# A change to a kernel

A Trainium2 kernel in raw Bass. Each change is traced through the code before it is run; then its result is given, and at the end why.

## The inputs

From the reference program:

~~~python
kernel_name = 'mk_xattn_ffn_d2_seqx_r4_24dd04'
~~~

The reference program's inputs, by name, type and shape:

~~~text
x: float32 [16, 256, 256]
ctx_1024: float32 [16, 120, 256]
fside_BxSxS2_0: float32 [16, 256, 120]
mask_BxS2_bf1: bool [16, 120]
L0_xattn_Wq: float32 [1024, 256]
L0_xattn_Wkv: float32 [2048, 256]
L0_xattn_Wout: float32 [256, 1024]
L0_xattn_b_out: float32 [256]
L0_ffn_Wg: float32 [8, 256]
L0_ffn_W1: float32 [8, 512, 256]
L0_ffn_W2: float32 [8, 256, 512]
L0_ffn_W3: float32 [8, 512, 256]
L1_xattn_Wq: float32 [256, 256]
L1_xattn_bq: float32 [256]
L1_xattn_Wk: float32 [256, 256]
L1_xattn_bk: float32 [256]
L1_xattn_Wv: float32 [256, 256]
L1_xattn_bv: float32 [256]
L1_xattn_beta_risk: float32 []
L1_xattn_beta_prio: float32 []
L1_xattn_beta_impl: float32 []
L1_ffn_weight: float32 [256, 256]
L1_ffn_aux_weight1: float32 [256, 256]
L1_ffn_aux_weight2: float32 [256, 256]
L1_ffn_bias: float32 [256]
~~~

## The kernel

This version passes the check below. Parts that the changes do not touch are left out, as marked.

~~~python
from contextlib import ExitStack
import concourse.bass as bass
from concourse import mybir
ALU = mybir.AluOpType
ACT = mybir.ActivationFunctionType
AX = mybir.AxisListType
F32 = mybir.dt.float32
F32R = mybir.dt.float32r
I32 = mybir.dt.int32
U32 = mybir.dt.uint32
U8 = mybir.dt.uint8
BF16 = mybir.dt.bfloat16
P = 128
B, S, D = 16, 256, 256
J = 120
H, DH = 16, 64
INNER = H * DH
TT = S // P
KD = D // P
# ... lines 20 to 22 left out
NT = B * TT
E, CAP, HID = 8, 512, 512
# ... lines 25 to 56 left out
def first_attention(nc, io, x1_dram, xn1_dram, ident, scores):
    with ExitStack() as ctx:
        def sb(name, shape, dt=F32):
            return ctx.enter_context(nc.sbuf_tensor("a_" + name, shape, dt))
        def ps(name):
            return ctx.enter_context(nc.psum_tensor("ap_" + name, [P, 512], F32))
        def sem(name):
            return ctx.enter_context(nc.semaphore("a_" + name))
# ... lines 65 to 79 left out
        bias = sb("bias", [P, B, J], BF16)
# ... lines 81 to 88 left out
        negmax = [sb(f"negmax{n}", [P, 2, TT * 2]) for n in range(2)]
# ... lines 90 to 106 left out
        w_in = [sem(f"w_in{n}") for n in range(2)]
        wk_in, small_in = sem("wk_in"), sem("small_in")
        w_hi, w_lo = sem("w_hi"), sem("w_lo")
# ... lines 110 to 125 left out
        exped, summed, inverted, normed = sem("exped"), sem("summed"), sem("inverted"), sem("normed")
# ... lines 127 to 157 left out
        def _(sp):
# ... lines 159 to 197 left out
        def _(pe):
            def mm3(out_ap, lhs, rhs, start, stop):
                (lh, ll), (rh, rl) = lhs, rhs
                nc.tensor.matmul(out_ap, lh, rh, start=start, stop=False)
                nc.tensor.matmul(out_ap, lh, rl, start=False, stop=False)
                return nc.tensor.matmul(out_ap, ll, rh, start=False, stop=stop)
            def job(beta, g, n):
# ... lines 205 to 211 left out
                bank, p = job_bank(g, n), b.par
# ... lines 213 to 218 left out
                elif kind == "v":
# ... lines 220 to 225 left out
                    for k in range(KD):
                        cols = slice(part * 512, part * 512 + 512)
# ... lines 228 to 239 left out
                elif kind == "q":
# ... lines 241 to 246 left out
                    for m in range(2):
                        mi = 2 * part + m
                        cols = slice(mi * P, mi * P + P)
# ... lines 250 to 252 left out
                elif kind == "y":
# ... lines 254 to 258 left out
                    for t in range(TT):
                        rows = slice(t * P, (t + 1) * P)
# ... lines 261 to 276 left out
            def sim(b, g):
# ... lines 278 to 282 left out
                for t in range(TT):
                    for hh in range(2):
                        for odd in range(2):
                            m, rows = 2 * g + hh, slice(DH * odd, DH * odd + DH)
# ... lines 287 to 302 left out
            def values(b, g):
# ... lines 304 to 307 left out
                for odd in range(2):
# ... lines 309 to 312 left out
                    for hh in range(2):
                        h = HG * g + 2 * hh + odd
                        cols = slice(h * DH, h * DH + DH)
# ... lines 316 to 331 left out
        def _(act):
# ... lines 333 to 340 left out
            def job(beta, g, n):
# ... lines 342 to 345 left out
                bank, p = job_bank(g, n), b.par
# ... lines 347 to 410 left out
        def _(pool):
# ... lines 412 to 417 left out
            def shift(b, g):
                n = nth(b, g)
                for odd in range(2):
                    pool.wait_ge(maxed, 2 * n + odd + 1)
                    ap = prob[g % 4][:, odd, :, :]
                    nc.gpsimd.tensor_tensor(ap, ap, negmax[g % 2][:, odd, :].unsqueeze(2).to_broadcast([P, TT * 2, J]),
                                            ALU.add).then_inc(shifted, 1)
            def normalise(b, g):
                n = nth(b, g)
                pool.wait_ge(inverted, n + 1)
                for odd in range(2):
                    ap = prob[g % 4][:, odd, :, :]
                    nc.gpsimd.tensor_tensor(ap, ap, rden[g % 2][:, odd, :].unsqueeze(2).to_broadcast([P, TT * 2, J]),
                                            ALU.mult).then_inc(normed, 1)
# ... lines 432 to 447 left out
        def _(dve):
            def lower(out_ap, whole, hi, signal):
                return nc.vector.tensor_tensor(out_ap, whole, hi.bitcast(F32), ALU.subtract).then_inc(signal, 1)
            def statistics(which, b, src):
# ... lines 452 to 460 left out
                nc.vector.tensor_scalar(var[which][:, :], mv[which][:, :, 1], EPS, None, ALU.add).then_inc(var_done[which], 1)
# ... lines 462 to 475 left out
            nc.vector.tensor_scalar(bias[:, :, :].rearrange("p b j -> p (b j)"), mask8[:, :], -NEG, NEG, ALU.mult, ALU.add).then_inc(bias_set, 1)
            dve.wait_ge(x_in[0], 16)
            statistics(0, Batch(0, 0), xin[0])
            for n, (w, s) in enumerate(((wq, 0), (wv, 1), (wo, 0))):
                dve.wait_ge(w_hi, n + 1)
# ... lines 481 to 486 left out
            dve.wait_ge(small_in, 32)
            def job(beta, g, n):
# ... lines 489 to 492 left out
                bank, p = job_bank(g, n), b.par
# ... lines 494 to 497 left out
                elif kind == "v":
                    dve.wait_ge(v_hi, 2 * b.n + part + 1)
                    cols = slice(part * 512, part * 512 + 512)
                    lower(vl[p][:, cols], bank[0:J, :], vh[p][:, cols], out["v"])
                elif kind == "y":
# ... lines 503 to 506 left out
                    nc.vector.tensor_tensor(x1[p][:, :, :], bank[:, :].rearrange("p (t c) -> p t c", t=TT),
                                            xres[p][:, :, :], ALU.add).then_inc(out["y"], 1)
                    dve.wait_ge(out["y"], b.n + 1)
                    nc.vector.tensor_tensor(x1[p][:, :, :], x1[p][:, :, :],
                                            bout[:, :].unsqueeze(1).to_broadcast([P, TT, D]), ALU.add).then_inc(x1_done, 1)
                    dve.wait_ge(x1_done, b.n + 1)
                    statistics(1, b, x1[p])
                else:
                    dve.wait_ge(made["gate"], b.n + 1)
                    nc.vector.tensor_copy(scores[:, :, bass.ds(TT * b.n, TT)].rearrange("p e t -> p t e"),
                                          bank[:, 0:TT * E].rearrange("p (t e) -> p t e", t=TT)).then_inc(out["gate"], 1)
            def add_bias(b, g):
# ... lines 519 to 521 left out
                for odd in range(2):
# ... lines 523 to 525 left out
                    nc.vector.tensor_tensor(prob[g % 4][:, odd, :, :], sim_ps[odd][:, 0:4 * J].rearrange("p (a j) -> p a j", j=J),
                                            bias[:, bass.ds(b.n, 1), :].to_broadcast([P, 4, J]), ALU.add).then_inc(biased, 1)
# ... lines 528 to 535 left out
            def sums(b, g):
                n = nth(b, g)
                dve.wait_ge(exped, 2 * n + 2)
                if b.at_least(1) or g >= 1:
                    dve.wait_ge(normed, 2 * n)
                nc.vector.tensor_reduce(den[g % 2][:, :, :], prob[g % 4][:, :, :, :], AX.X, ALU.add).then_inc(summed, 1)
# ... lines 542 to 549 left out
            def out_rest(b, g):
                n = nth(b, g)
                for odd in range(2):
                    dve.wait_ge(o_hi, 2 * n + odd + 1)
                    rows = slice(DH * odd, DH * odd + DH)
                    lower(otl[rows, 2 * g:2 * g + 2, :].rearrange("p a b -> p (a b)"), pv_ps[odd][0:DH, :],
                          oth[rows, 2 * g:2 * g + 2, :].rearrange("p a b -> p (a b)"), o_lo)
            def block_of(beta):
                for g in range(GROUPS):
# ... lines 559 to 581 left out
                        if c.at_least(2):
                            split_context(c)
                    if g == 3 and d.real():
                        if d.at_least(2):
                            dve.wait_ge(xn1_stored[d.par], 16 * d.turn)
# ... lines 587 to 594 stand in the diff
        def ps(name):
            return ctx.enter_context(nc.psum_tensor("rp_" + name, [P, 512], F32))
        def sem(name):
            return ctx.enter_context(nc.semaphore("r_" + name))
        wide = [P, E, NT]
# ... lines 600 to 640 left out
        u = sb("u", [P, KD])
        s0 = sb("s0", [P, 1])
        ctxt = [sb(f"ctxt{n}", [P, KD, J]) for n in range(2)]
        cnt_ps = [ps("cnt0"), ps("cnt1")]
        sum_ps = ps("sum")
# ... lines 646 to 652 stand in the diff
        over_set, counted, limits_set = sem("over_set"), sem("counted"), sem("limits_set")
        step_done, ranked = sem("step_done"), sem("ranked")
        max_set, max_all, grown_set = sem("max_set"), sem("max_all"), sem("grown_set")
        onehot, gathered, slot_set = sem("onehot"), sem("gathered"), sem("slot_set")
        slots_stored = sem("slots_stored")
# ... lines 658 to 660 left out
        block = ctx.enter_context(nc.Block())
        @block.sync
        def _(sp):
            for dst, name in ((wq_n, "wq1"), (wk_n, "wk1"), (wv_t, "wv1t"), (w_t, "ffwt"), (a1_n, "ffa1"), (a2_n, "ffa2")):
                sp.dma_start(dst[:, :, :], io[name]).then_inc(w_in, 16)
            sp.dma_start(bq[:, :], io["bq"]).then_inc(w_in, 16)
            sp.dma_start(bk[:, :], io["bk"]).then_inc(w_in, 16)
# ... lines 668 to 673 stand in the diff
                    sp.dma_start(ctxt[c][:, :, :], io["ctxt"][2 * i + c]).then_inc(ctx_in[c], 16)
# ... lines 675 to 680 stand in the diff
            pool.memset(onesf[:, :], 1.0).then_inc(ones_set, 1)
            pool.memset(tri[:, :], 0.0).then_inc(zero_tri, 1)
            pool.wait_ge(zero_tri, 1)
            pool.affine_select(out=tri[:, :], in_=tri[:, :], compare_op=ALU.is_gt, fill=1.0, base=0,
                               pattern=[[-1, P]], channel_multiplier=1).then_inc(tri_set, 1)
# ... lines 686 to 693 left out
            pool.wait_ge(consts, 1)
            pool.memset(keep[:, :, 0:1], 0.0).then_inc(consts, 1)
            pool.wait_ge(iota_set, 2)
            nc.gpsimd.tensor_copy(values_of[:, :, :], iota[:, :].unsqueeze(2).to_broadcast([P, 32, NT])).then_inc(consts, 1)
            nc.gpsimd.tensor_copy(tile_no[:, :], iota[:, :]).then_inc(consts, 1)
# ... lines 699 to 704 stand in the diff
            def fold(out_cols, pairs, signal=True):
                nonlocal folds
                if folds:
                    pe.wait_ge(fold_read, folds)
# ... lines 709 to 713 left out
            def cols(t):
                return slice(t * P, (t + 1) * P)
            def fold_squares(n):
                lhs, rhs = ((wk_n, wq_n), (a1_n, w_t), (wa_t, a2_n))[n]
                fold(None, [(fold_ps[:, m * D:(m + 1) * D], [(lhs[:, k, cols(m)], rhs[:, k, :]) for k in range(KD)]) for m in range(KD)])
            def fold_columns():
                pe.wait_ge(bc_set, 1)
                fold(None, [(fold_ps[:, m:m + 1], [(wq_n[:, k, cols(m)], bk[:, k:k + 1]) for k in range(KD)]) for m in range(KD)]
                     + [(fold_ps[:, 2 + m:3 + m], [(wk_n[:, k, cols(m)], bq[:, k:k + 1]) for k in range(KD)]) for m in range(KD)]
# ... lines 723 to 726 left out
            def second_keys(i, c):
                pe.wait_ge(ctx_in[c], 16 * (i + 1))
                if not (isinstance(i, int) and i == 0):
                    pe.wait_ge(m_read, 2 * i + (c - 1))
                for m in range(KD):
                    for k in range(KD):
                        nc.tensor.matmul(m_ps[c][:, m * J:(m + 1) * J], gt[:, k, cols(m)], ctxt[c][:, k, :],
# ... lines 734 to 737 left out
            def second_values(i, c):
                if not (isinstance(i, int) and i == 0):
# ... lines 740 to 744 left out
            for h in range(2):
                last = nc.tensor.transpose(sum_ps[:, h * P:(h + 1) * P],
                                           scores[:, 4 * h:4 * h + 4, :].rearrange("p e t -> p (e t)"), ident[:, :])
# ... lines 748 to 751 left out
            pe.wait_ge(w_in, 16 * 9)
# ... lines 753 to 777 left out
            for h in range(2):
                last = nc.tensor.transpose(fold_ps[:, h * P:(h + 1) * P], limits[:, h, :].bitcast(F32), ident[:, :])
# ... lines 780 to 800 left out
        def _(act):
            act.wait_ge(w_in, 16 * 9)
            nc.scalar.copy(bqb[:, :, :], bq[:, :].unsqueeze(2).to_broadcast([P, KD, P])).then_inc(bc_set, 1)
            for n, dst in enumerate((gt, wa_t, ffn_w)):
                act.wait_ge(folded, n + 1)
                nc.scalar.copy(dst[:, :, :].rearrange("p a b -> p (a b)"), fold_ps[:, :]).then_inc(fold_read, 1)
            act.wait_ge(folded, 4)
            nc.scalar.copy(w2b[:, :, :], fold_ps[:, 2:4].unsqueeze(2).to_broadcast([P, KD, P])).then_inc(bc_set, 1)
            nc.scalar.copy(u[:, :], fold_ps[:, 0:2]).then_inc(bc_set, 1)
            nc.scalar.mul(s0[:, :], fold_ps[:, 4:5], D ** -0.5).then_inc(bc_set, 1)
            act.wait_ge(bc_set, 4)
            def read(i, c):
                act.wait_ge(m_made, 2 * i + (c + 1))
                b = 2 * i + c
                for m in range(KD):
                    nc.scalar.activation(keys_m[:, bass.ds(KD * b + m, 1), :].rearrange("p a j -> p (a j)"), m_ps[c][:, m * J:(m + 1) * J], ACT.Identity, bias=u[:, m:m + 1])
                nc.scalar.activation(keys_bias[:, bass.ds(b, 1), :].rearrange("p a j -> p (a j)"), m_ps[c][:, 2 * J:3 * J], ACT.Identity, scale=D ** -0.5,
                                     bias=s0[:, 0:1]).then_inc(m_read, 1)
                act.wait_ge(v_made, 2 * i + (c + 1))
                nc.scalar.copy(values[:, bass.ds(b, 1), :].rearrange("p a j -> p (a j)"), v_ps[c][0:J, 0:D]).then_inc(v_read, 1)
# ... lines 821 to 826 stand in the diff
        def _(dve):
            V = nc.vector
            done = [0]
            def then(ins):
# ... lines 831 to 838 left out
            def reach(n):
                dve.wait_ge(cand_set, n + 1)
                for h in range(2):
                    last = V.tensor_scalar(reached[:, h, :], turned[:, h, :], cand[:, h:h + 1].bitcast(F32), 0.0,
                                           ALU.is_ge, ALU.add, accum_out=count2[:, h:h + 1])
# ... lines 844 to 848 left out
            V.tensor_scalar(back[:, :], cnt_ps[0][:, 0:2], CAP - 0.5, float(1 << 31), ALU.is_lt, ALU.mult).then_inc(back_set, 1)
# ... lines 850 to 854 left out
            def one_bit(n, c):
# ... lines 856 to 861 left out
                V.scalar_tensor_tensor(out=back[:, :], in0=cnt_ps[c % 2][:, 0:2], scalar=CAP - 0.5, in1=now[:, :],
                                       op0=ALU.is_lt, op1=ALU.mult).then_inc(back_set, 1)
# ... lines 864 to 873 left out
            V.tensor_reduce(pmax[:, :], scores[:, :, :], AX.X, ALU.max).then_inc(max_set, 1)
            dve.wait_ge(counted, 33)
            least = fold_ps[:, 0:E * NT].rearrange("p (e t) -> p e t", e=E)
            V.tensor_tensor(over[:, :, :], scores[:, :, :], least, ALU.is_gt).then_inc(over_set, 1)
            V.tensor_tensor(equal[:, :, :], scores[:, :, :], least, ALU.is_equal).then_inc(over_set, 1)
# ... lines 879 to 893 left out
            V.tensor_tensor(chosen[:, :, :], rank[:, :, :], over[:, :, :], ALU.add).then_inc(over_set, 1)
            dve.wait_ge(max_all, 1)
            V.tensor_tensor(grown[:, :, :], scores[:, :, :], expert_max[:, :].unsqueeze(2).to_broadcast(wide),
                            ALU.subtract).then_inc(grown_set, 1)
            dve.wait_ge(counted, 36)
            up_to(place)
            then(V.tensor_tensor(place[:, :, :], place[:, :, :], chosen[:, :, :], ALU.mult))
            then(V.tensor_scalar(place[:, :, :], place[:, :, :], -1.0, None, ALU.add))
# ... lines 902 to 908 left out
            then(V.tensor_tensor(grown[:, :, :], grown[:, :, :], chosen[:, :, :], ALU.mult))
            V.tensor_reduce(gsum[:, :], grown[:, :, :], AX.X, ALU.add).then_inc(grown_set, 1)
            dve.wait_ge(counted, 37)
            then(V.tensor_copy(count[:, :], sum_ps[:, 0:E]))
            V.reciprocal(expert_inv[:, :], count[:, :])
# ... lines 914 to 917 left out
            for e in range(E):
# ... lines 919 to 924 left out
                then(V.tensor_tensor(C[e % 2][:, 0, :, :], C[e % 2][:, 1, :, :],
                                     tile_no[:, :].unsqueeze(1).to_broadcast([P, 16, NT]), ALU.mult))
                V.tensor_scalar(C[e % 2][:, 1, :, :], C[e % 2][:, 1, :, :], row_no[:, 0:1], None, ALU.mult).then_inc(onehot, 1)
# ... lines 928 to 931 left out
            V.scalar_tensor_tensor(out=slot[:, :, :], in0=slotf[:, :, 0, :], scalar=float(P), in1=slotf[:, :, 1, :],
                                   op0=ALU.mult, op1=ALU.add).then_inc(slot_set, 1)
def expert_loop(eng, body):
    for c in range(2):
        body(0, c)
    with eng.Fori(1, E // 2 - 1) as i:
        for c in range(2):
# ... lines 939 to 947 stand in the diff
        def ps(name):
# ... lines 949 to 957 stand in the diff
        xgh = sb("xgh", [P, KD, CAP], F32R)
        xgl = sb("xgl", [P, KD, CAP], F32R)
        prod = sb("prod", [P, D])
        gate = [sb(f"gate{n}", [P, QT]) for n in range(2)]
# ... lines 962 to 972 stand in the diff
        g_ps = [ps("g0"), ps("g1")]
# ... lines 974 to 983 stand in the diff
        block = ctx.enter_context(nc.Block())
        @block.sync
        def _(sp):
            sp.dma_start(slots[:, :, :], slots_dram.rearrange("e (p q) -> p e q", p=P)).then_inc(slots_in, 16)
# ... lines 988 to 998 stand in the diff
            def gather(i, c):
                e = 2 * i + c
# ... lines 1001 to 1025 stand in the diff
            def mm3(out_ap, lhs, rhs, start, stop):
                (lh, ll), (rh, rl) = lhs, rhs
                nc.tensor.matmul(out_ap, lh, rh, start=start, stop=False)
                nc.tensor.matmul(out_ap, lh, rl, start=False, stop=False)
                return nc.tensor.matmul(out_ap, ll, rh, start=False, stop=stop)
            def turn(i, c):
                e = 2 * i + c
                pe.wait_ge(x_in[c], 16 * QT * (i + 1))
                for k in range(KD):
                    if not (isinstance(e, int) and e == 0):
                        pe.wait_ge(t_lo, 2 * e - 1 + k)
                    for q in range(QT):
                        last = nc.tensor.transpose(t_ps[k][:, q * P:(q + 1) * P], xg[c][:, q, k * P:(k + 1) * P], ident[:, :])
                    last.then_inc(t_made, 1)
            def up(i, c):
# ... lines 1041 to 1068 stand in the diff
            def body(i, c):
                up(i, c)
                if c == 0:
# ... lines 1072 to 1087 stand in the diff
                    act.wait_ge(t_made, 2 * e + k + 1)
# ... lines 1089 to 1115 stand in the diff
                for n in range(2):
# ... lines 1117 to 1126 stand in the diff
            V.tensor_scalar(negmax[:, :], expert_max[:, :], -1.0, None, ALU.mult).then_inc(signs, 1)
            V.tensor_scalar(halfinv[:, :], expert_inv[:, :], 0.5, None, ALU.mult).then_inc(signs, 1)
            dve.wait_ge(small_in, 16)
            dve.wait_ge(signs, 2)
            def score(i, c):
                e = 2 * i + c
                dve.wait_ge(x_in[c], 16 * QT * (i + 1))
# ... lines 1134 to 1155 stand in the diff
                dve.wait_ge(exped, e + 1)
# ... lines 1157 to 1180 stand in the diff
    SC = D ** -0.5
    with ExitStack() as ctx:
        def sb(name, shape, dt=F32):
            return ctx.enter_context(nc.sbuf_tensor("l_" + name, shape, dt))
        def ps(name):
            return ctx.enter_context(nc.psum_tensor("lp_" + name, [P, 512], F32))
        sems = []
        def sem(name):
            sems.append(ctx.enter_context(nc.semaphore("l_" + name)))
            return sems[-1]
# ... lines 1191 to 1205 left out
        negmax = sb("negmax", [P, TT])
# ... lines 1207 to 1214 left out
        small_in = sem("small_in")
# ... lines 1216 to 1226 left out
        sim_made, att_done, max_done, exped, inverted = sem("sim_made"), sem("att_done"), sem("max_done"), sem("exped"), sem("inverted")
        pt_made, pt_out, pv_made, x3_done = sem("pt_made"), sem("pt_out"), sem("pv_made"), sem("x3_done")
        ff_made, pre_done, tanh_done, res_done = sem("ff_made"), sem("pre_done"), sem("tanh_done"), sem("res_done")
# ... lines 1230 to 1246 left out
        def _(sp):
            sp.dma_start(betas[:, :], io["betas"].unsqueeze(0).to_broadcast([P, 3])).then_inc(small_in, 16)
            sp.dma_start(bias_w[:, :], io["ffb"].unsqueeze(0).to_broadcast([P, D])).then_inc(small_in, 16)
# ... lines 1250 to 1256 left out
            def body(n):
                if n.real():
                    loads(n)
                b = n.shift(-5)
                if b.real():
                    sp.wait_ge(res_done, b.n + 1)
                    sp.dma_start(out_view[b.n], res[b.c % 2][:, :, :]).then_inc(stored[b.c % 2], 16)
# ... lines 1264 to 1267 left out
        def _(pe):
# ... lines 1269 to 1277 left out
            def scores(b):
# ... lines 1279 to 1286 left out
            def attention(b):
                pe.wait_ge(exped, b.n + 1)
# ... lines 1289 to 1310 left out
            def body(n):
                if n.shift(-2).real():
                    scores(n.shift(-2))
                if n.shift(-3).real():
                    attention(n.shift(-3))
                if n.shift(-5).real():
                    feed(n.shift(-5))
                if n.shift(-4).real():
                    transposes(1, n.shift(-4))
                if n.shift(-1).real():
                    transposes(0, n.shift(-1))
                if n.shift(-3).real():
                    mix(n.shift(-3))
            loop(pe, body, LAGS)
        @block.scalar
        def _(act):
            act.wait_ge(coef_set, 2)
            def sides(b):
# ... lines 1329 to 1331 left out
                nc.scalar.mul(sided[b.c % 2][:, :, :], side[b.c % 2][:, :, :], coef[:, 0:1]).then_inc(sided_a, 1)
            def xt_copy(which, b):
# ... lines 1334 to 1336 left out
                nc.scalar.copy(xt[which][:, :, :].rearrange(flat), xt_ps[which][:, :]).then_inc(xt_out[which], 1)
            def exps(b):
# ... lines 1339 to 1341 left out
                for t in range(TT):
                    last = nc.scalar.activation(att[b.c % 2][:, t, :], att[b.c % 2][:, t, :], ACT.Exp, bias=negmax[:, t:t + 1],
                                                accum_out=den[:, t:t + 1])
                last.then_inc(exped, 1)
            def pt_copy(b):
# ... lines 1347 to 1349 left out
                nc.scalar.copy(pt[:, :], pt_ps[0:J, 0:S]).then_inc(pt_out, 1)
            def tanh(b):
                act.wait_ge(pre_done, b.n + 1)
                nc.scalar.activation(pre[:, :, :], pre[:, :, :], ACT.Tanh).then_inc(tanh_done, 1)
            def body(n):
                if n.shift(-3).real():
                    pt_copy(n.shift(-3))
                if n.shift(-4).real():
                    xt_copy(1, n.shift(-4))
                if n.shift(-1).real():
                    xt_copy(0, n.shift(-1))
                if n.shift(-2).real():
                    exps(n.shift(-2))
                if n.shift(-5).real():
                    tanh(n.shift(-5))
                if n.real():
                    sides(n)
            loop(act, body, LAGS)
        @block.gpsimd
        def _(pool):
# ... lines 1370 to 1374 left out
            def add_keys(b):
                pool.wait_ge(sided_a, b.n + 1)
                nc.gpsimd.tensor_tensor(sided[b.c % 2][:, :, :], sided[b.c % 2][:, :, :],
                                        keys_bias[:, bass.ds(b.n, 1), :].to_broadcast([P, TT, J]), ALU.add).then_inc(sided_b, 1)
            def finish(b):
                pool.wait_ge(tanh_done, b.n + 1)
                if b.at_least(2):
                    pool.wait_ge(stored[b.c % 2], 16 * b.turn(2))
                nc.gpsimd.tensor_tensor(res[b.c % 2][:, :, :], pre[:, :, :], x3[b.c % 4][:, :, :], ALU.add).then_inc(res_done, 1)
            def body(n):
                if n.shift(-5).real():
                    finish(n.shift(-5))
                if n.shift(-3).real():
                    rsqrt(1, n.shift(-3))
                if n.real():
                    rsqrt(0, n)
                    add_keys(n)
            loop(pool, body, LAGS)
        @block.vector
        def _(dve):
            V = nc.vector
            dve.wait_ge(small_in, 32)
            V.tensor_tensor(coef[:, :], betas[:, 0:1], betas[:, 1:2], ALU.add).then_inc(pre_set, 1)
            dve.wait_ge(pre_set, 1)
            dve.wait_ge(coef_set, 1)
            V.tensor_tensor(coef[:, :], coef[:, :], betas[:, 2:3], ALU.subtract).then_inc(coef_set, 1)
            def statistics(which, b, src):
# ... lines 1402 to 1410 left out
                V.tensor_scalar(var[which][:, :], mv[which][:, :, 1], EPS, None, ALU.add).then_inc(var_done[which], 1)
# ... lines 1412 to 1419 left out
            def add_side(b):
# ... lines 1421 to 1424 left out
                V.scalar_tensor_tensor(out=att[b.c % 2][:, :, :], in0=sim_ps[:, 0:TT * J].rearrange("p (t j) -> p t j", t=TT), scalar=SC,
                                       in1=sided[b.c % 2][:, :, :], op0=ALU.mult, op1=ALU.add).then_inc(att_done, 1)
                dve.wait_ge(att_done, b.n + 1)
                if b.at_least(1):
                    dve.wait_ge(exped, b.n)
                V.tensor_reduce(negmax[:, :], att[b.c % 2][:, :, :], AX.X, ALU.max, negate=True).then_inc(max_done, 1)
            def invert(b):
                dve.wait_ge(exped, b.n + 1)
# ... lines 1433 to 1444 left out
            def biased(b):
# ... lines 1446 to 1448 left out
                V.tensor_tensor(pre[:, :, :], ff_ps[:, :].rearrange("p (t c) -> p t c", t=TT),
                                bias_w[:, :].unsqueeze(1).to_broadcast([P, TT, D]), ALU.add).then_inc(pre_done, 1)
            def body(n):
                b1, b2, b3, b4, b5 = (n.shift(-lag) for lag in range(1, 6))
                if b3.real():
                    invert(b3)
                if b4.real():
                    normal(1, b4, x3[b4.c % 4])
                if b1.real():
                    normal(0, b1, x2[b1.c % 4])
                if b2.real():
                    add_side(b2)
                if b5.real():
                    biased(b5)
                if b3.real():
                    attended(b3)
                if n.real():
                    dve.wait_ge(x_in[n.c % 4], 16 * (n.turn(4) + 1))
                    statistics(0, n, x2[n.c % 4])
            loop(dve, body, LAGS)
def clear_semaphores(nc, sems):
    with nc.Block() as block:
        @block.gpsimd
        def _(pool):
            for s in sems:
                pool.sem_clear(s)
def make_identity(nc, ident):
    with nc.semaphore("identity_zero") as zeroed, nc.Block() as block:
        @block.gpsimd
        def _(pool):
            pool.memset(ident[:, :], 0.0).then_inc(zeroed, 1)
            pool.wait_ge(zeroed, 1)
            pool.affine_select(out=ident[:, :], in_=ident[:, :], compare_op=ALU.not_equal, fill=1.0, base=0,
                               pattern=[[-1, P]], channel_multiplier=1).then_inc(zeroed, 1)
            pool.wait_ge(zeroed, 2)
def rows_first(w):
    w = w.T
    return w.reshape(w.shape[0] // P, P, w.shape[1]).transpose(1, 0, 2)
def tiled(w):
    return w.reshape(w.shape[0] // P, P, w.shape[1]).transpose(1, 0, 2)
def layout(inputs):
# ... lines 1490 to 1493 left out
    return {
# ... lines 1495 to 1500 left out
        "we": np.stack([np.stack([rows_first(a[w][e]).reshape(P, -1) for w in ("L0_ffn_W1", "L0_ffn_W3", "L0_ffn_W2")], 1) for e in range(E)]),
        "wg": a["L0_ffn_Wg"], "fside": a["fside_BxSxS2_0"], "ffb": a["L1_ffn_bias"],
# ... lines 1503 to 1505 left out
def program(nc, io, out_dram):
    x1_dram = nc.dram_tensor("x1", [B * S, D], F32, kind="Internal").ap()
    xn1_dram = nc.dram_tensor("xn1", [B * S, D], F32, kind="Internal").ap()
    slots_dram = nc.dram_tensor("slot_tokens", [E, CAP], U32, kind="Internal").ap()
    with ExitStack() as ctx:
        def sb(name, shape, dt=F32):
            return ctx.enter_context(nc.sbuf_tensor(name, shape, dt))
        ident = sb("ident", [P, P])
        scores = sb("scores", [P, E, NT])
        make_identity(nc, ident)
        first_attention(nc, io, x1_dram, xn1_dram, ident, scores)
# ... lines 1517 to 1524 stand in the diff
    import concourse.bacc as bacc
    from concourse.bass_utils import run_bass_kernel_spmd
    nc = bacc.Bacc("TRN2", target_bir_lowering=False, num_devices=1)
    arrays, io = {}, {}
    for name, a in layout(inputs).items():
        a = np.ascontiguousarray(a)
        arrays[f"in_{name}"] = a
        io[name] = nc.dram_tensor(f"in_{name}", a.shape, mybir.dt.from_np(a.dtype), kind="ExternalInput").ap()
    out_dram = nc.dram_tensor("out", [B, S, D], F32, kind="ExternalOutput").ap()
    program(nc, io, out_dram)
    result = run_bass_kernel_spmd(nc, [arrays], core_ids=[0])
    return result.results[0]["out"]
~~~

## The check

Each version is built for the chip and then run in the instruction-level simulator with its race detector on. The run must end, and the outputs must be finite and agree with the reference within bounds. A version can fail by a data race, a semaphore race, a deadlock, NaN or inf, wrong values, a read of memory that it has not written, or a refusal by the build. The simulator fills memory that was never written with NaN and refuses most reads of bytes that still belong to an earlier tile.

## Change 1, to the kernel above

~~~diff
--- before.py
+++ after.py
@@ -587,8 +587,9 @@
                             dve.wait_ge(made["x1t"], d.n - 1)
                         normal(1, d, x1[d.par], xn1[d.par], xn1_done)
             pipeline(dve, block_of)
-def route(nc, io, ident, scores, slots_dram, expert_max, expert_inv, second):
+def route(nc, io, ident, scores, slots_dram, expert_max, expert_inv, second, weights):
     gt, keys_m, keys_bias, values, ffn_w = second
+    wraw, up_h, up_l, _, _ = weights
     with ExitStack() as ctx:
         def sb(name, shape, dt=F32):
             return ctx.enter_context(nc.sbuf_tensor("r_" + name, shape, dt))
@@ -646,7 +647,7 @@
         fold_ps = ps("fold")
         m_ps = [ps("m0"), ps("m1")]
         v_ps = [ps("v0"), ps("v1")]
-        w_in = sem("w_in")
+        w_in, expert_in, expert_hi, expert_lo = sem("w_in"), sem("expert_in"), sem("expert_hi"), sem("expert_lo")
         consts, ones_set, zero_tri, tri_set, iota_set = sem("consts"), sem("ones_set"), sem("zero_tri"), sem("tri_set"), sem("iota_set")
         blocks_zero, blocks_set, turn_made, turn_read = sem("blocks_zero"), sem("blocks_set"), sem("turn_made"), sem("turn_read")
         bit_set, cand_set, flip_set, back_set = sem("bit_set"), sem("cand_set"), sem("flip_set"), sem("back_set")
@@ -668,6 +669,8 @@
             sp.dma_start(bv[:, :], io["bv"].rearrange("(a c) -> a c", a=1)).then_inc(w_in, 16)
             for n in range(2):
                 sp.dma_start(ctxt[n][:, :, :], io["ctxt"][n]).then_inc(ctx_in[n], 16)
+            for n in range(2):
+                sp.dma_start(wraw[n][:, :, :], io["we"][n]).then_inc(expert_in, 16)
             with sp.Fori(1, B // 2) as i:
                 for c in range(2):
                     sp.wait_ge(v_made, 2 * i + (c - 1))
@@ -675,6 +678,7 @@
             sp.wait_ge(slot_set, E + 1)
             sp.dma_start(slots_dram.rearrange("e (a b) -> a e b", a=32), slot[:, :, :]).then_inc(slots_stored, 16)
             sp.wait_ge(slots_stored, 16)
+            sp.wait_ge(expert_in, 32)
         @block.gpsimd
         def _(pool):
             pool.memset(ones[:, :], 1.0).then_inc(ones_set, 1)
@@ -699,6 +703,8 @@
             nc.gpsimd.tensor_copy(row_no[:, :], row[:, :]).then_inc(consts, 1)
             pool.wait_ge(max_set, 1)
             nc.gpsimd.partition_all_reduce(expert_max[:, :], pmax[:, :], P, bass.bass_isa.ReduceOp.max).then_inc(max_all, 1)
+            pool.wait_ge(expert_hi, 1)
+            nc.gpsimd.tensor_tensor(up_l[0][:, :, :], wraw[0][:, 0:2, :], up_h[0][:, :, :].bitcast(F32), ALU.subtract).then_inc(expert_lo, 1)
         @block.tensor
         def _(pe):
             folds = 0
@@ -821,6 +827,8 @@
             with act.Fori(0, B // 2) as i:
                 for c in range(2):
                     read(i, c)
+            act.wait_ge(expert_in, 32)
+            nc.scalar.copy(up_h[0][:, :, :], wraw[0][:, 0:2, :]).then_inc(expert_hi, 1)
             act.wait_ge(grown_set, 1)
             nc.scalar.activation(grown[:, :, :], grown[:, :, :], ACT.Exp).then_inc(grown_set, 1)
         @block.vector
@@ -939,9 +947,10 @@
             body(i, c)
     for c in range(2):
         body(E // 2 - 1, c)
-def experts(nc, io, x1_dram, xn1_dram, slots_dram, ident, expert_max, expert_inv):
+def experts(nc, io, x1_dram, xn1_dram, slots_dram, ident, expert_max, expert_inv, weights):
     QT = CAP // P
     HT = HID // P
+    wraw, up_h, up_l, down_h, down_l = weights
     with ExitStack() as ctx:
         def sb(name, shape, dt=F32):
             return ctx.enter_context(nc.sbuf_tensor("e_" + name, shape, dt))
@@ -949,9 +958,6 @@
             return ctx.enter_context(nc.psum_tensor("ep_" + name, [P, 512], F32))
         def sem(name):
             return ctx.enter_context(nc.semaphore("e_" + name))
-        wraw = [sb(f"wraw{n}", [P, 3, KD * HID]) for n in range(2)]
-        wh = [sb(f"wh{n}", [P, 3, KD * HID], F32R) for n in range(2)]
-        wl = [sb(f"wl{n}", [P, 3, KD * HID], F32R) for n in range(2)]
         wg = sb("wg", [P, E, D])
         slots = sb("slots", [P, E, QT], U32)
         xg = [sb(f"xg{n}", [P, QT, D]) for n in range(2)]
@@ -962,11 +968,9 @@
         weight = [sb(f"weight{n}", [P, QT]) for n in range(2)]
         negmax = sb("negmax", [P, E])
         halfinv = sb("halfinv", [P, E])
-        th = [sb(f"th{n}", [P, CAP]) for n in range(2)]
-        gated = [sb(f"gated{n}", [P, CAP]) for n in range(2)]
         hid = [sb(f"hid{n}", [P, CAP]) for n in range(2)]
-        hh = sb("hh", [P, HT, CAP], F32R)
-        hl = sb("hl", [P, HT, CAP], F32R)
+        hh = [sb(f"hh{n}", [P, HT, CAP], F32R) for n in range(2)]
+        hl = [sb(f"hl{n}", [P, HT, CAP], F32R) for n in range(2)]
         y = [sb(f"y{n}", [P, QT, D]) for n in range(2)]
         t_ps = [ps("t0"), ps("t1")]
         u_ps = [ps("u0"), ps("u1")]
@@ -974,10 +978,10 @@
         y_ps = [ps("y0"), ps("y1")]
         small_in, slots_in = sem("small_in"), sem("slots_in")
         w_in = [sem(f"w_in{n}") for n in range(2)]
-        w_hi, w_lo = sem("w_hi"), sem("w_lo")
+        up_hi, up_lo, down_hi, down_lo = sem("up_hi"), sem("up_lo"), sem("down_hi"), sem("down_lo")
         x_in = [sem(f"x_in{n}") for n in range(2)]
         added = [sem(f"added{n}") for n in range(2)]
-        signs, products, gates_done, exped, weighted = sem("signs"), sem("products"), sem("gates_done"), sem("exped"), sem("weighted")
+        signs, gates_done, exped, weighted = sem("signs"), sem("gates_done"), sem("exped"), sem("weighted")
         t_made, t_hi, t_lo = sem("t_made"), sem("t_hi"), sem("t_lo")
         up_made, tanh_done, gated_done, hid_done, h_hi, h_lo = (sem(n) for n in ("up_made", "tanh_done", "gated_done", "hid_done", "h_hi", "h_lo"))
         y_made, y_done = sem("y_made"), sem("y_done")
@@ -988,11 +992,9 @@
             sp.dma_start(wg[:, :, :].rearrange("p e c -> p (e c)"), io["wg"].rearrange("(a e) c -> a (e c)", a=1).to_broadcast([P, E * D])).then_inc(small_in, 16)
             def load(i, c):
                 sp.dma_start(wraw[c][:, :, :], io["we"][2 * i + c]).then_inc(w_in[c], 16)
-            load(0, 0)
-            load(0, 1)
             with sp.Fori(1, E // 2) as i:
                 for c in range(2):
-                    sp.wait_ge(w_lo, 2 * i + (c - 1))
+                    sp.wait_ge(down_lo, 2 * i + (c - 1))
                     load(i, c)
         @block.gpsimd
         def _(pool):
@@ -1001,25 +1003,26 @@
                 for q in range(QT):
                     pool.indirect_dma_start(out=xg[c][:, q, :], out_offset=None, in_=xn1_dram,
                                             in_offset=bass.IndirectOffsetOnAxis(ap=slots[:, e, q:q + 1], axis=0)).then_inc(x_in[c], 16)
-            def scatter(i, c):
-                e = 2 * i + c
-                pool.wait_ge(y_done, e + 1)
+            def scatter(e):
+                c = e % 2
+                if e >= 1:
+                    pool.wait_ge(added[1 - c], 16 * QT * ((e - 1) // 2 + 1))
                 for q in range(QT):
+                    if q % 2 == 0:
+                        pool.wait_ge(y_done, 2 * e + q // 2 + 1)
                     pool.indirect_dma_start(out=x1_dram, out_offset=bass.IndirectOffsetOnAxis(ap=slots[:, e, q:q + 1], axis=0),
                                             in_=y[c][:, q, :], in_offset=None, compute_op=ALU.add).then_inc(added[c], 16)
             pool.wait_ge(slots_in, 16)
             gather(0, 0)
             gather(0, 1)
-            for i in range(E // 2):
-                for c in range(2):
-                    e = 2 * i + c
-                    if e + 2 < E:
-                        pool.wait_ge(t_made, 2 * (e + 1))
-                        pool.wait_ge(gates_done, e + 1)
-                        gather(i + 1, c)
-                    if e >= 1:
-                        pool.wait_ge(added[1 - c], 16 * QT * ((e - 1) // 2 + 1))
-                    scatter(i, c)
+            for e in range(E):
+                if e + 2 < E:
+                    pool.wait_ge(t_made, 2 * (e + 1))
+                    pool.wait_ge(gates_done, QT * (e + 1))
+                    gather(e // 2 + 1, e % 2)
+                if e >= 1:
+                    scatter(e - 1)
+            scatter(E - 1)
             pool.wait_ge(added[1], 16 * QT * (E // 2))
         @block.tensor
         def _(pe):
@@ -1041,28 +1044,30 @@
                 e = 2 * i + c
                 pe.wait_ge(t_hi, 2 * e + 2)
                 pe.wait_ge(t_lo, 2 * e + 2)
-                pe.wait_ge(w_hi, e + 1)
-                pe.wait_ge(w_lo, e + 1)
+                if not (isinstance(e, int) and e == 0):
+                    pe.wait_ge(up_hi, e)
+                    pe.wait_ge(up_lo, e)
                 for m in range(HT):
                     if not (isinstance(e, int) and e == 0 and m < 2):
                         pe.wait_ge(hid_done, HT * e + m - 1)
                     for bank, w in ((u_ps[m % 2], 0), (g_ps[m % 2], 1)):
                         for k in range(KD):
                             cols = slice(k * HID + m * P, k * HID + (m + 1) * P)
-                            last = mm3(bank[:, :], (wh[c][:, w, cols], wl[c][:, w, cols]), (xgh[:, k, :], xgl[:, k, :]),
+                            last = mm3(bank[:, :], (up_h[c][:, w, cols], up_l[c][:, w, cols]), (xgh[:, k, :], xgl[:, k, :]),
                                        k == 0, k == KD - 1)
                         last.then_inc(up_made, 1)
-            def down(i, c):
-                e = 2 * i + c
-                pe.wait_ge(h_hi, HT * (e + 1))
-                pe.wait_ge(h_lo, HT * (e + 1))
+            def down(e, c):
+                pe.wait_ge(h_hi, HT * e + HT)
+                pe.wait_ge(h_lo, HT * e + HT)
+                pe.wait_ge(down_hi, e + 1)
+                pe.wait_ge(down_lo, e + 1)
                 for q in range(QT):
                     if not (isinstance(e, int) and e == 0) and q % 2 == 0:
-                        pe.wait_ge(y_done, e)
+                        pe.wait_ge(y_done, 2 * e - 1 + q // 2)
                     for m in range(HT):
                         rows, cols = slice(q * P, (q + 1) * P), slice(m * D, (m + 1) * D)
-                        last = mm3(y_ps[q // 2][:, (q % 2) * D:(q % 2 + 1) * D], (hh[:, m, rows], hl[:, m, rows]),
-                                   (wh[c][:, 2, cols], wl[c][:, 2, cols]), m == 0, m == HT - 1)
+                        last = mm3(y_ps[q // 2][:, (q % 2) * D:(q % 2 + 1) * D], (hh[c][:, m, rows], hl[c][:, m, rows]),
+                                   (down_h[c][:, cols], down_l[c][:, cols]), m == 0, m == HT - 1)
                     if q % 2:
                         last.then_inc(y_made, 1)
             turn(0, 0)
@@ -1072,16 +1077,14 @@
                     turn(i, 1)
                 elif not (isinstance(i, int) and i == E // 2 - 1):
                     turn(i + 1, 0)
-                down(i, c)
+                if c == 1:
+                    down(2 * i, 0)
+                elif not (isinstance(i, int) and i == 0):
+                    down(2 * i - 1, 1)
             expert_loop(pe, body)
+            down(E - 1, 1)
         @block.scalar
         def _(act):
-            def split_weights(i, c):
-                e = 2 * i + c
-                act.wait_ge(w_in[c], 16 * (i + 1))
-                if not (isinstance(i, int) and i == 0):
-                    act.wait_ge(y_made, 2 * e - 2)
-                nc.scalar.copy(wh[c][:, :, :], wraw[c][:, :, :]).then_inc(w_hi, 1)
             def leading(i, c):
                 e = 2 * i + c
                 for k in range(KD):
@@ -1089,27 +1092,8 @@
                     if not (isinstance(e, int) and e == 0) and k == 0:
                         act.wait_ge(up_made, 2 * HT * e)
                     nc.scalar.copy(xgh[:, k, :], t_ps[k][:, :]).then_inc(t_hi, 1)
-            act.wait_ge(small_in, 16)
-            leading(0, 0)
-            split_weights(0, 0)
-            split_weights(0, 1)
-            def body(i, c):
+            def outputs(i, c):
                 e = 2 * i + c
-                act.wait_ge(gates_done, e + 1)
-                nc.scalar.activation(weight[c][:, :], gate[c][:, :], ACT.Exp, bias=negmax[:, bass.ds(e, 1)]).then_inc(exped, 1)
-                for m in range(HT):
-                    act.wait_ge(up_made, 2 * HT * e + (2 * m + 1))
-                    if not (isinstance(e, int) and e == 0 and m < 2):
-                        act.wait_ge(gated_done, HT * e + (m - 1))
-                    nc.scalar.activation(th[m % 2][:, :], u_ps[m % 2][:, :], ACT.Tanh, scale=0.5).then_inc(tanh_done, 1)
-                    act.wait_ge(hid_done, HT * e + (m + 1))
-                    if not (isinstance(e, int) and e == 0) and m == 0:
-                        act.wait_ge(y_made, 2 * e)
-                    nc.scalar.copy(hh[:, m, :], hid[m % 2][:, :]).then_inc(h_hi, 1)
-                if c == 0:
-                    leading(i, 1)
-                elif not (isinstance(i, int) and i == E // 2 - 1):
-                    leading(i + 1, 0)
                 act.wait_ge(weighted, e + 1)
                 if not (isinstance(i, int) and i == 0):
                     act.wait_ge(added[c], 16 * QT * i)
@@ -1117,10 +1101,42 @@
                     act.wait_ge(y_made, 2 * e + (n + 1))
                     for q in (2 * n, 2 * n + 1):
                         last = nc.scalar.mul(y[c][:, q, :], y_ps[n][:, (q % 2) * D:(q % 2 + 1) * D], weight[c][:, q:q + 1])
-                last.then_inc(y_done, 1)
-                if not (isinstance(i, int) and i == E // 2 - 1):
-                    split_weights(i + 1, c)
+                    last.then_inc(y_done, 1)
+            act.wait_ge(small_in, 16)
+            leading(0, 0)
+            def body(i, c):
+                e = 2 * i + c
+                act.wait_ge(gates_done, QT * e + QT)
+                if not (isinstance(i, int) and i == 0):
+                    act.wait_ge(y_done, 2 * e - 2)
+                nc.scalar.activation(weight[c][:, :], gate[c][:, :], ACT.Exp, bias=negmax[:, bass.ds(e, 1)]).then_inc(exped, 1)
+                for m in range(HT):
+                    act.wait_ge(up_made, 2 * HT * e + (2 * m + 1))
+                    if not (isinstance(e, int) and e == 0 and m < 2):
+                        act.wait_ge(h_lo, HT * e + (m - 1))
+                    nc.scalar.activation(hid[m % 2][:, :], u_ps[m % 2][:, :], ACT.Tanh, scale=0.5).then_inc(tanh_done, 1)
+                    act.wait_ge(hid_done, HT * e + (m + 1))
+                    if not (isinstance(i, int) and i == 0) and m == 0:
+                        act.wait_ge(y_made, 2 * e - 2)
+                    nc.scalar.copy(hh[c][:, m, :], hid[m % 2][:, :]).then_inc(h_hi, 1)
+                if c == 0:
+                    after = (i, 1)
+                else:
+                    after = (i + 1, 0)
+                there = not (isinstance(i, int) and i == E // 2 - 1 and c == 1)
+                if there:
+                    leading(*after)
+                    if not (isinstance(i, int) and i == 0 and c == 0):
+                        act.wait_ge(w_in[1 - c], 16 * (i + c)) if not (isinstance(i, int) and i + c == 0) else None
+                        act.wait_ge(up_made, 2 * HT * e)
+                    nc.scalar.copy(up_h[1 - c][:, :, :], wraw[1 - c][:, 0:2, :]).then_inc(up_hi, 1)
+                nc.scalar.copy(down_h[c][:, :], wraw[c][:, 2, :]).then_inc(down_hi, 1)
+                if c == 1:
+                    outputs(i, 0)
+                elif not (isinstance(i, int) and i == 0):
+                    outputs(i - 1, 1)
             expert_loop(act, body)
+            outputs(E // 2 - 1, 1)
         @block.vector
         def _(dve):
             V = nc.vector
@@ -1134,22 +1150,17 @@
                 if not (isinstance(i, int) and i == 0):
                     dve.wait_ge(exped, e - 1)
                 for q in range(QT):
-                    dve.wait_ge(products, QT * e + q) if not (isinstance(e, int) and e == 0 and q == 0) else None
-                    V.tensor_tensor(prod[:, :], xg[c][:, q, :], wg[:, bass.ds(e, 1), :].rearrange("p a c -> p (a c)"), ALU.mult).then_inc(signs, 1)
-                    dve.wait_ge(signs, QT * e + (q + 3))
-                    V.tensor_reduce(gate[c][:, q:q + 1], prod[:, :], AX.X, ALU.add).then_inc(products, 1)
-                dve.wait_ge(products, QT * (e + 1))
-                V.tensor_copy(gate[c][:, :], gate[c][:, :]).then_inc(gates_done, 1)
+                    if not (isinstance(e, int) and e == 0 and q == 0):
+                        dve.wait_ge(gates_done, QT * e + q)
+                    V.scalar_tensor_tensor(out=prod[:, :], in0=xg[c][:, q, :], scalar=1.0,
+                                           in1=wg[:, bass.ds(e, 1), :].rearrange("p a c -> p (a c)"),
+                                           op0=ALU.mult, op1=ALU.mult, accum_out=gate[c][:, q:q + 1]).then_inc(gates_done, 1)
             def rest(i, c):
                 e = 2 * i + c
                 for k in range(KD):
                     dve.wait_ge(t_hi, 2 * e + (k + 1))
                     V.tensor_tensor(xgl[:, k, :], t_ps[k][:, :], xgh[:, k, :].bitcast(F32), ALU.subtract).then_inc(t_lo, 1)
-            def split_weights(i, c):
-                dve.wait_ge(w_hi, 2 * i + (c + 1))
-                V.tensor_tensor(wl[c][:, :, :], wraw[c][:, :, :], wh[c][:, :, :].bitcast(F32), ALU.subtract).then_inc(w_lo, 1)
             rest(0, 0)
-            split_weights(0, 0)
             score(0, 0)
             def body(i, c):
                 e = 2 * i + c
@@ -1157,24 +1168,22 @@
                 V.tensor_scalar(weight[c][:, :], weight[c][:, :], halfinv[:, bass.ds(e, 1)], None, ALU.mult).then_inc(weighted, 1)
                 for m in range(HT):
                     dve.wait_ge(tanh_done, HT * e + (m + 1))
-                    V.scalar_tensor_tensor(out=gated[m % 2][:, :], in0=th[m % 2][:, :], scalar=1.0, in1=u_ps[m % 2][:, :],
+                    V.scalar_tensor_tensor(out=hid[m % 2][:, :], in0=hid[m % 2][:, :], scalar=1.0, in1=u_ps[m % 2][:, :],
                                            op0=ALU.add, op1=ALU.mult).then_inc(gated_done, 1)
                     dve.wait_ge(gated_done, HT * e + (m + 1))
                     dve.wait_ge(up_made, 2 * HT * e + (2 * m + 2))
-                    if not (isinstance(e, int) and e == 0 and m < 2):
-                        dve.wait_ge(h_lo, HT * e + (m - 1))
-                        dve.wait_ge(h_hi, HT * e + (m - 1))
-                    V.tensor_tensor(hid[m % 2][:, :], gated[m % 2][:, :], g_ps[m % 2][:, :], ALU.mult).then_inc(hid_done, 1)
+                    V.tensor_tensor(hid[m % 2][:, :], hid[m % 2][:, :], g_ps[m % 2][:, :], ALU.mult).then_inc(hid_done, 1)
                     dve.wait_ge(h_hi, HT * e + (m + 1))
-                    V.tensor_tensor(hl[:, m, :], hid[m % 2][:, :], hh[:, m, :].bitcast(F32), ALU.subtract).then_inc(h_lo, 1)
-                if c == 0:
-                    rest(i, 1)
-                    split_weights(i, 1)
-                    score(i, 1)
-                elif not (isinstance(i, int) and i == E // 2 - 1):
-                    rest(i + 1, 0)
-                    split_weights(i + 1, 0)
-                    score(i + 1, 0)
+                    V.tensor_tensor(hl[c][:, m, :], hid[m % 2][:, :], hh[c][:, m, :].bitcast(F32), ALU.subtract).then_inc(h_lo, 1)
+                if not (isinstance(i, int) and i == E // 2 - 1 and c == 1):
+                    after = (i, 1) if c == 0 else (i + 1, 0)
+                    rest(*after)
+                    dve.wait_ge(up_hi, e + 1)
+                    V.tensor_tensor(up_l[1 - c][:, :, :], wraw[1 - c][:, 0:2, :], up_h[1 - c][:, :, :].bitcast(F32),
+                                    ALU.subtract).then_inc(up_lo, 1)
+                    score(*after)
+                dve.wait_ge(down_hi, e + 1)
+                V.tensor_tensor(down_l[c][:, :], wraw[c][:, 2, :], down_h[c][:, :].bitcast(F32), ALU.subtract).then_inc(down_lo, 1)
             expert_loop(dve, body)
 def second_layer(nc, io, x2_dram, out_dram, ident, second):
     _, keys_m, keys_bias, values, ffn_w = second
@@ -1517,8 +1526,14 @@
         expert_max, expert_inv = sb("expert_max", [P, E]), sb("expert_inv", [P, E])
         second = (sb("second_fold", [P, KD, D]), sb("second_keys", [P, B * KD, J]), sb("second_bias", [P, B, J]),
                   sb("second_values", [J, B, D]), sb("second_ffn", [P, KD, D]))
-        route(nc, io, ident, scores, slots_dram, expert_max, expert_inv, second)
-        experts(nc, io, x1_dram, xn1_dram, slots_dram, ident, expert_max, expert_inv)
+        with ExitStack() as of_experts:
+            def ring(name, shape, dt):
+                return [of_experts.enter_context(nc.sbuf_tensor(f"{name}{n}", shape, dt)) for n in range(2)]
+            weights = (ring("expert_raw", [P, 3, KD * HID], F32), ring("expert_up_hi", [P, 2, KD * HID], F32R),
+                       ring("expert_up_lo", [P, 2, KD * HID], F32R), ring("expert_down_hi", [P, KD * HID], F32R),
+                       ring("expert_down_lo", [P, KD * HID], F32R))
+            route(nc, io, ident, scores, slots_dram, expert_max, expert_inv, second, weights)
+            experts(nc, io, x1_dram, xn1_dram, slots_dram, ident, expert_max, expert_inv, weights)
         second_layer(nc, io, x1_dram, out_dram, ident, second)
 def kernel(**inputs):
     import numpy as np
~~~

### Trace

1. The hunks, in order.
- `route` receives `weights`, and gains the semaphores `expert_in`, `expert_hi`, `expert_lo`.
- Route SP loads `wraw[0]` and `wraw[1]`, then waits `expert_in` 32 at its end.
- Route Pool writes `up_l[0]`; route ACT writes `up_h[0]`.
- `experts` drops `wh`, `wl`, `th`, `gated` and doubles `hh`, `hl`. `w_hi`, `w_lo` become `up_hi`, `up_lo`, `down_hi`, `down_lo`; `products` goes.
- SP drops the first two loads and waits on `down_lo`.
- Pool scatters one expert late; `y_done` counts 2 per expert, `gates_done` 4.
- PE runs `down` one expert late.
- ACT writes Tanh into `hid`, splits the weight copy in two, runs `outputs` one expert late.
- DVE `score` becomes one instruction with `accum_out`; `hid` is updated in place.
- `program` allocates the weight rings around both phases.

Constants: QT = HT = 4, KD = 2, e = 2i+c, 0 to 7.

2. Space during `experts`, KiB per partition: weights 24+16+16+8+8 = 72; `second` 2+15+7.5+16+2 = 42.5; `ident` and `scores` 1.5; `wg` 8, `xg` 8, `xgh`/`xgl` 8, `prod` 1, `hid` 4, `hh`/`hl` 32, `y` 8. Total about 185. The Trainium skill, SBUF — State Buffer, gives about 208 usable, so over 20 remain. The buffers of `route` are mostly left out, so its total cannot be formed.

3. Route additions. Two DMAs share `expert_in`; can a partial count pass? Both waits ask for 32, the full sum. Pool reads `wraw[0]` and `up_h[0]` after `expert_hi` 1, which follows ACT's wait for 32. All Pool operands are SBUF. Is there a cycle? ACT raises `expert_hi` before `act.wait_ge(grown_set, 1)`, and Pool raises `max_all` before waiting on `expert_hi`: none. Nothing waits on `expert_lo`, and `up(0)` skips `up_hi`/`up_lo`, so PE's read of `up_l[0]` rests on the end of the route block. The Trainium skill does not say what a block end orders, nor whether Pool may write F32R. Both stay open.

4. Loads into `wraw`. Load (i,c) brings `w_in[c]` to 16i. ACT body e copies expert e+1 after `w_in[1 - c]` ≥ 16(i+c). At e=0 it is skipped (expert 1 came in `route`); e=1: `w_in[0]` 16, expert 2; e=2: `w_in[1]` 16, expert 3; e=6: `w_in[1]` 48, expert 7; e=7 has no copy. All match. The read `wraw[c][:, 2, :]` in body e follows the wait made in body e−1. Can a load overwrite a slot still read? Load e waits `down_lo` ≥ e−1, the `down_l` subtraction of expert e−2, itself behind `down_hi`. The up reads of that slot precede `up_lo`, then PE `up(e-2)`, `up_made`, `tanh_done`, and so that DVE body. The slot is free.

5. `up_h`, `up_l`. Body e raises `up_hi` and `up_lo` to e+1, for expert e+1; `up(e)` waits for e. Counts agree, last value 7. The slot `1 - c` was last read by `up(e-1)`, finished at `up_made` = 8e, which is `act.wait_ge(up_made, 2 * HT * e)`. DVE writes `up_l` after `up_hi` e+1, inheriting that order.

6. `down_h`, `down_l`, `hh`, `hl`. Slot c was last read by `down(e-2)`, finished at `y_made` = 2e−2. ACT waits for this at m=0: e=2 gives 2, e=7 gives 12. The `down_h[c]` copy comes later in the same stream. `hl[c]` follows `h_hi`, `down_l[c]` follows `down_hi` e+1. `down(e)` waits `h_hi`, `h_lo` 4e+4 and `down_hi`, `down_lo` e+1. The slice `cols` reaches 4·256 = 1024 = KD·HID, in bounds.

7. `hid` in place, with n = 4e+m. Tanh n overwrites `hid[m % 2]`, last read by the `hl` subtraction n−2, which brings `h_lo` to n−1: this is the new `act.wait_ge(h_lo, HT * e + (m - 1))`. That subtraction waited on `h_hi`, so ACT's own copy is done as well, and the removed DVE waits are replaced. The chain `tanh_done`, `gated_done`, `hid_done`, `h_hi` at n+1 orders each rewrite. Bank `u_ps` is read by ACT, then by DVE after `tanh_done`, and rewritten by PE after `hid_done` n−1. Each DVE instruction has at most one PSUM input. The value is still (tanh+1)·u·g.

8. `y_ps` and `y`. `outputs(e)` raises `y_done` to 2e+1 after bank 0, 2e+2 after bank 1. `down(e)` waits 2e−1 at q=0 and 2e at q=2, the reads of the same bank by expert e−1; for e=1, values 1 and 2. ACT reads bank 0 while PE writes bank 1, different banks. `scatter(e)` waits 2e+1 for q=0,1 and 2e+2 for q=2,3; the Trainium skill, PSUM — Partial Sum Buffer, has ScalarE's queue strictly FIFO, and the increment sits on the second `mul`. Rewriting `y[c]` waits `added[c]` 64i; `outputs(i - 1, 1)` at i=1 waits for 0, and `y[1]` has no earlier reader. `scatter(e)` waits for all 64 of scatter e−1, so accumulating DMAs of two experts never overlap. The final wait 256 on `added[1]` is four scatters of 64.

9. `weight`, `gate`, `prod`. Exp for e overwrites `weight[c]`, read by `outputs(e-2)`, now issued at the end of body e−1; `act.wait_ge(y_done, 2 * e - 2)` is its completion. `gate[c]` is rewritten after `exped` e−1 and read after `gates_done` 4e+4. `prod` rewrites wait for `gates_done` 4e+q. `gather(e+2)` waits `t_made` 2(e+1) and `gates_done` 4(e+1), both readers of `xg[c]`. Whether `accum_out` sums when `op1` is mult, the Trainium skill does not say; open.

10. Deadlock. PE body e: `up(e)`, `turn(e+1)`, `down(e-1)`. `turn(e+1)` needs the gather from Pool trip e−1, which needs `t_made` 2e, `gates_done` 4e and the issue of scatter e−3, fed by ACT body e−2. `down(e-1)` needs ACT and DVE body e−1 only. ACT body e needs `turn(e+1)`, load e+1 (`down_lo` e, DVE body e−1), `down(e-1)`, and scatter e−3. DVE body e needs `t_hi` and `up_hi` from ACT body e, raised before its `outputs`. First trips: `down(0)` runs in PE body 1 after `turn(2)`, whose gather needs `t_made` 2 and `gates_done` 4, both from the prologues. Tail: `down(7, 1)`, `outputs(3, 1)`, `scatter(7)` reach `y_made` 16 and `y_done` 16. Every wait points backwards.

11. Forecast. No printed line yields a fault. Three points of steps 3 and 9 stay open: the unwaited `expert_lo`, the F32R write on Pool, and the `accum_out` sum. Inside `experts` the riskiest new access is the Tanh write into `hid[m % 2]`, closed by `act.wait_ge(h_lo, HT * e + (m - 1))`, followed by the `down_h[c]` copy, closed by `act.wait_ge(y_made, 2 * e - 2)`. The version should pass.

Verdict before the run: it passes the check (chance of passing: 66 in 100).

### Result

The version passed the check.

## Why change 1 passed

A near version failed with a data race:

~~~text
RaceCondition: Single-core race (core 0)
WRITE(e_prod) without proper synchronization with prior op WRITE(e_prod) which is DVE instruction #1282, but this WRITE is only synchronized with DVE instructions through #1279.
Prior Instruction I-7816 : DVE TensorScalarPtr wait:S[e_x_in0]>=64 out=[dt.float32@e_prod_set:[[256, 128], [1, 256]], dt.float32@e_gate0_set:[[4, 128], [1, 1]]] in=[dt.float32@e_xg0_set:[[1024, 128], [1, 256]], 1, dt.float32@e_wg_set:[[2048, 128], [1, 256]]] op0=AluOpType.mult reverse0=False op1=AluOpType.mult reverse1=False apply_transpose=False is_tensor_scalar_addr=False is_scalar_tensor_tensor=True is_tensor_tensor_scan=False negate_second_output=False 
[cut]
~~~

From that version to this one:

~~~diff
--- before.py
+++ after.py
@@ -1019,5 +1019,5 @@
                 if e + 2 < E:
                     pool.wait_ge(t_made, 2 * (e + 1))
-                    pool.wait_ge(gates_done, e + 1)
+                    pool.wait_ge(gates_done, QT * (e + 1))
                     gather(e // 2 + 1, e % 2)
                 if e >= 1:
@@ -1107,5 +1107,7 @@
             def body(i, c):
                 e = 2 * i + c
-                act.wait_ge(gates_done, e + 1)
+                act.wait_ge(gates_done, QT * e + QT)
+                if not (isinstance(i, int) and i == 0):
+                    act.wait_ge(y_done, 2 * e - 2)
                 nc.scalar.activation(weight[c][:, :], gate[c][:, :], ACT.Exp, bias=negmax[:, bass.ds(e, 1)]).then_inc(exped, 1)
                 for m in range(HT):
@@ -1149,8 +1151,9 @@
                     dve.wait_ge(exped, e - 1)
                 for q in range(QT):
-                    last = V.scalar_tensor_tensor(out=prod[:, :], in0=xg[c][:, q, :], scalar=1.0,
-                                                  in1=wg[:, bass.ds(e, 1), :].rearrange("p a c -> p (a c)"),
-                                                  op0=ALU.mult, op1=ALU.mult, accum_out=gate[c][:, q:q + 1])
-                last.then_inc(gates_done, 1)
+                    if not (isinstance(e, int) and e == 0 and q == 0):
+                        dve.wait_ge(gates_done, QT * e + q)
+                    V.scalar_tensor_tensor(out=prod[:, :], in0=xg[c][:, q, :], scalar=1.0,
+                                           in1=wg[:, bass.ds(e, 1), :].rearrange("p a c -> p (a c)"),
+                                           op0=ALU.mult, op1=ALU.mult, accum_out=gate[c][:, q:q + 1]).then_inc(gates_done, 1)
             def rest(i, c):
                 e = 2 * i + c
~~~

The fragile place is the new `score`, where four `scalar_tensor_tensor` instructions per expert all write the single scratch buffer `prod` on VectorE. The old loop kept `prod` apart through `products` and `signs`; those waits left with the old code. The passing version replaces them: each instruction increments `gates_done`, and `dve.wait_ge(gates_done, QT * e + q)` holds the next write until the previous one completes, skipped only at e=0, q=0.

The near version issued the four back to back with one increment on the last. The message reports WRITE(e_prod) against the prior WRITE(e_prod), I-7816, which waits on `e_x_in0` ≥ 64 and writes `e_gate0`: likely q=0 of `score(0, 0)` against q=1, the second instruction not being named. The deciding rule comes from the message: a write after a write on VectorE needs synchronization, even for a buffer nobody reads. The Trainium skill, VectorE: DVE Perf Modes, measures only same-engine read-after-write, so harm on a chip from this pair is not established.

With four increments per expert, the consumers were rescaled: Pool waits `QT * (e + 1)` before refilling `xg[c]`, ACT waits `QT * e + QT` before reading `gate[c]`. Leaving those at e+1 would release them early (not run). The diff also adds `act.wait_ge(y_done, 2 * e - 2)` before the Exp into `weight[c]`; the printed message does not concern that buffer.

The trace in hindsight. The forecast was right. Step 9 decided it: "`prod` rewrites wait for `gates_done` 4e+q", with the rescaled Pool and ACT waits. Step 11 ranked `hid` riskiest and did not name `prod`, where the near version broke. The result settles, for the simulator and build only, the open points of steps 2, 3 and 9: the unwaited `expert_lo` before PE reads `up_l[0]`, the F32R write on Pool, the `accum_out` sum, and the space of `route`. Step 2 could not form the total of `route`, whose buffers are mostly left out; step 3 rested on block-end ordering.

To carry over. When several instructions are fused into one with `accum_out` and their waits are removed, check that repeated writes to the shared scratch output on the same engine still wait on each other, and rescale every consumer of a semaphore whose increments per trip changed.
